# Convolution, stepwise-trained MLP weights, local attention and two-axis scan

A Trainium2 kernel in raw Bass, and a series of changes to it. Each change is traced through the code, then its result is given.

Five engine programs run side by side in one block and are ordered only by hand-written semaphores. The core is a loop of `NS` = 16 trips in which PE runs a small two-layer network and its backward pass, ScalarE evaluates the activations and evicts PSUM, and DVE and Pool do the elementwise work. Weight gradients accumulate in PSUM: `momentum(0)` and `momentum(1)` share banks 0 and 1, `momentum(2)` and `momentum(3)` share banks 2 and 3. In each trip DVE adds that momentum to a decayed weight copy (`qe`, `q10`) that Pool made in the trip before (in the first trip an initial copy), then scales the momentum with `mom_scale`, after which PE adds new gradients. The gradients are matmuls over 32-partition row tiles, and PE waits on its own `pe_round` count wherever a different row tile is about to write a bank.

## The inputs

The reference program's inputs, by name, type and shape:

~~~text
x: float32 [8, 16, 16, 64]
L0_conv_weight: float32 [144, 16, 16]
L0_conv_bias: float32 [16, 16]
L0_conv_gamma: float32 [16]
L0_conv_beta: float32 [16]
L0_conv_alpha: float32 [1]
L1_conv_Wq: float32 [64, 64]
L1_conv_Wk: float32 [64, 64]
L1_conv_Wv: float32 [64, 64]
L1_conv_w_lr: float32 [64]
L1_conv_w_forget: float32 [64]
L1_conv_w_eta: float32 [64]
L1_conv_w1_0: float32 [64, 128]
L1_conv_w2_0: float32 [128, 64]
L1_conv_w1_1: float32 [64, 128]
L1_conv_w2_1: float32 [128, 64]
L2_conv_W_qkv: float32 [192, 64]
L3_conv_in_w: float32 [64, 192]
L3_conv_in_b: float32 [192]
L3_conv_out_w: float32 [64, 64]
L3_conv_out_b: float32 [64]
L3_conv_gamma: float32 [64]
L3_conv_beta: float32 [64]
~~~

## The kernel

This version passes the check below. Parts that the changes do not touch are left out, as marked.

~~~python
from contextlib import ExitStack
import numpy as np
import concourse.bass as bass
from concourse import mybir
F32 = mybir.dt.float32
BF16 = mybir.dt.bfloat16
ALU = mybir.AluOpType
ACT = mybir.ActivationFunctionType
AX_X = mybir.AxisListType.X
B, H, W, C = 8, 16, 16, 64
BH, J = 2, 4
HW = H * W
POS = J * HW
NT = 2 * POS
P = 128
E1 = 128
NS = H
TOK = B * W
NK = 9
PADW = H + 6
NHD = 8
BANK = 512
GEPS = 1e-5
GC = 0.044715
GS = float(np.sqrt(2.0 / np.pi))
EXP_PARTS = ((0, 4), (4, NK))
NORM_BANK = (7, 7, 5)
UP_BANKS = ((0, 1, 3, 7), (0, 1, 2, 3))
POOL_SET = {"zero": 1, "inv512": 2, "xpad": 3, "bd": 5, "kv": 7, "scan": 11}
MOMENTUM = ((0, BANK // 2), (0, 0), (2, BANK // 2), (2, 0))
GRAD_SCALE = 2.0 / (W * C)
MAX_LR = 0.1
CONST_COLS = {}
def _const_layout():
    at = 0
    for name, width in (("ident", P), ("pair_half", P), ("sum16", P), ("ones64", P), ("dup64", P),
                        ("center", C), ("center_t", P), ("half_sel", 2 * P), ("tok_sel", J * P), ("gate_scale", 2),
                        ("eps", 1), ("head_sum", 2 * 32)):
        CONST_COLS[name] = (at, at + width)
        at += width
    return at
NCONST = _const_layout()
PARAM_COLS = {}
def _param_layout():
    at = 0
    for name, width in (("conv_bias", 2), ("conv_gamma", 2), ("conv_beta", 2), ("conv_alpha", 1), ("wk", P), ("wv", P),
                        ("wq", P), ("gates", 6), ("mats_e", 3 * C), ("w1_0", E1), ("attn_q", P),
                        ("attn_k", P), ("attn_v", P), ("scan_w", 3 * P), ("scan_b", 3), ("out_w", P), ("out_b", 1),
                        ("ln_gamma", 1), ("ln_beta", 1)):
        PARAM_COLS[name] = (at, at + width)
        at += width
    return at
NPARAM = _param_layout()
def conv_attn_scan_kernel(nc, xs_d, band_d, const_d, param_d, out_d):
    ctx = ExitStack()
    with ctx:
        def sb(name, shape):
            return ctx.enter_context(nc.sbuf_tensor(name, shape, F32))
        sems = {}
        def sem(name):
            if name not in sems:
                sems[name] = ctx.enter_context(nc.semaphore(name))
            return sems[name]
        ps = ctx.enter_context(nc.psum_tensor("ps", [P, 8, BANK], F32))
# ... lines 65 to 67 left out
        def cst(name, rows=P):
            a, b = CONST_COLS[name]
            return const[0:rows, a:b]
        def par(name):
            a, b = PARAM_COLS[name]
            return param[:, a:b]
        ident = cst("ident")
        def carve(arena):
            at = [0]
            def take(*dims):
                n = int(np.prod(dims))
                flat = arena[:, at[0]:at[0] + n]
                at[0] += n
                if len(dims) == 1:
                    return flat
                names = "abc"[:len(dims)]
                return flat.rearrange(f"p ({' '.join(names)}) -> p {' '.join(names)}", **dict(zip(names, dims)))
            return take
# ... lines 86 to 132 left out
        dz0_tok = mem_cols(P)
        dh_tok = mem_cols(P)
        mem_cols(BANK + 2 * P)
        zero = sb("zero", [P, BANK])
        zero_bf = zero[:, 0:BANK // 2].bitcast(BF16)
        act_u = sb("act_u", [P, 2, P])
        z_sq = sb("z_sq", [P, 2, P])
# ... lines 140 to 170 left out
        def momentum(m, pairs=slice(0, 2)):
            bank, col = MOMENTUM[m]
            return ps[:, bank + pairs.start:bank + pairs.stop, col:col + BANK // 2]
        def two_banks(buf):
            return buf.rearrange("p (b n) -> p b n", b=2)
        th1 = ps[:, 4, P:2 * P]
        def acc_half(i):
            return slice(i * POS // 2, (i + 1) * POS // 2)
        ROW = W * (H + 1)
# ... lines 180 to 201 left out
        NWC = 4
        def seq_w(buf, lo, hi):
            return buf[:, :].rearrange("p (b w s) -> p b s w", w=W, s=H + 1)[:, lo:hi, 1:H + 1, :]
        def seq_b(buf, n):
            return buf[:, :].rearrange("p (w h s) -> p s h w", w=W, h=H)[:, 1 + 2 * n:3 + 2 * n]
        def seqs_b(buf, wc):
            n = W // NWC * H * (B + 1)
            return buf[:, wc * n:(wc + 1) * n]
        def bhw(ap, n=B):
            return ap.rearrange("p (b h w) -> p b h w", b=n, h=H)
        def shifted(buf, n):
            dy, dx = 3 * (n // 3), 3 * (n % 3)
            return buf[:, :, dy:dy + H, dx:dx + W]
        block = ctx.enter_context(nc.Block())
        @block.sync
        def _(sp):
            sp.dma_start(xs[:, :, :], xs_d).then_inc(sem("x_in"), 16)
            sp.dma_start(const[:, :], const_d).then_inc(sem("const_in"), 16)
            sp.dma_start(band[:, :], band_d).then_inc(sem("band_in"), 16)
            sp.dma_start(param[:, :], param_d).then_inc(sem("param_in"), 16)
            for q, half_ready in enumerate(("xo_ready", "xo_last")):
                sp.wait_ge(sem(half_ready), 1)
                sp.dma_start(out_d[:, q, :, :], xo[:, q, :, :]).then_inc(sem("out_done"), 16)
            sp.wait_ge(sem("out_done"), 32)
        @block.gpsimd
        def _(pool):
            pool.memset(zero[:, :], 0.0).then_inc(sem("pool_set"), 1)
            pool.memset(inv512[:, :], 1.0 / 512.0).then_inc(sem("pool_set"), 1)
            pool.memset(xpad[:, :, :, :], 0.0).then_inc(sem("pool_set"), 1)
            pool.memset(k_all[:, :], 0.0).then_inc(sem("pool_set"), 1)
            pool.memset(v_neg[:, :], 0.0).then_inc(sem("pool_set"), 1)
            pool.memset(kpad[:, :, :, :], 0.0).then_inc(sem("pool_set"), 1)
            pool.memset(vpad[:, :, :, :], 0.0).then_inc(sem("pool_set"), 1)
            pool.wait_ge(sem("const_in"), 16)
            pool.sem_inc(sem("pool_past"), 1)
            with pool.Fori(0, NS) as t:
                def kept_part(m, new):
                    pool.wait_ge(sem(new), t + 1)
                    pool.sem_inc(sem("pool_past"), 1)
                    pool.tensor_tensor(qe[:, m, :].rearrange("p (b d) -> p b d", b=8),
                                       we[:, m, :].rearrange("p (b d) -> p b d", b=8),
                                       keep_e[:, bass.ts(t, 8)].unsqueeze(2).broadcast_to([P, 8, C]),
                                       ALU.mult).then_inc(sem("kept_" + new), 1)
                def slope_factor(i, squared, ready, done):
                    pool.wait_ge(sem(squared), t + 1)
                    pool.sem_inc(sem("pool_past"), 1)
                    pool.tensor_scalar(z_e[:, i, :], z_sq[:, i, :], 6.0 * GC * GS, 2.0 * GS, ALU.mult, ALU.add).then_inc(sem("pool_link"), 1)
                    pool.wait_ge(sem(ready), t + 1)
                    pool.wait_ge(sem("pool_link"), 5 * t + 3 * i + 1)
                    pool.tensor_tensor(z_f[:, i, :], z_e[:, i, :], act_u[:, i, :], ALU.mult).then_inc(sem("pool_link"), 1)
                    pool.wait_ge(sem("pool_link"), 5 * t + 3 * i + 2)
                    pool.sem_inc(sem("pool_past"), 1)
                    pool.tensor_scalar(z_g[:, i, :], z_f[:, i, :], -1.0, None, ALU.add).then_inc(sem(done), 1)
                kept_part(1, "w11_new")
                pool.wait_ge(sem("w10_new"), 2 * t + 2)
                pool.sem_inc(sem("pool_past"), 1)
                pool.tensor_tensor(q10[:, :].rearrange("p (j e) -> p j e", j=J), w10[:, :].rearrange("p (j e) -> p j e", j=J),
                                   keep_d[:, bass.ts(t, J)].unsqueeze(2).broadcast_to([P, J, E1]),
                                   ALU.mult).then_inc(sem("kept_w10_new"), 1)
                slope_factor(0, "z0_sq", "u0_ready", "factor0")
                pool.wait_ge(sem("tanh0"), t + 1)
                pool.sem_inc(sem("pool_past"), 1)
                pool.tensor_scalar(z_t0[:, 1, :], z_t0[:, 0, :], -1.0, None, ALU.add).then_inc(sem("pool_link"), 1)
                pool.wait_ge(sem("factor0"), t + 1)
                pool.wait_ge(sem("pool_link"), 5 * t + 3)
                pool.tensor_tensor(z_p[:, 0, :], z_t0[:, 1, :], z_g[:, 0, :], ALU.mult).then_inc(sem("slope0"), 1)
                pool.wait_ge(sem("slope0"), t + 1)
                slope_factor(1, "z1_sq", "u1_ready", "factor1")
                kept_part(0, "w20_new")
                kept_part(2, "w21_new")
            def separators(buf, length):
                pool.memset(buf[:, :].rearrange("p (n s) -> p n s", s=length + 1)[:, :, 0], 0.0).then_inc(sem("pool_set"), 1)
            pool.wait_ge(sem("hf_done"), 2)
            separators(lam, H)
            separators(inp, H)
            for n in range(1, NK, 2):
                pool.wait_ge(sem("pv_ready"), n + 1)
                if n > 1:
                    pool.wait_ge(sem("odd_sum"), n // 2)
                pool.tensor_tensor(prod[0], prod[0], prod[1 + n // 2 % 2], ALU.add).then_inc(sem("odd_sum"), 1)
            pool.wait_ge(sem("pv_ready"), NK + 1)
            pool.tensor_tensor(xc[:, acc_half(0)], acc[:, acc_half(0)], xc[:, acc_half(0)], ALU.add).then_inc(sem("x3_ready"), 1)
            pool.wait_ge(sem("pv_ready"), NK + 2)
            separators(lam_b, B)
            separators(inp_b, B)
            def scan_input(n):
                pool.wait_ge(sem("silu"), n + 1)
                pool.wait_ge(sem("lam_ready"), 2 * n + 2)
                pool.tensor_tensor(seq_w(inp, 2 * n, 2 * n + 2), bhw(rest)[:, 2 * n:2 * n + 2], bhw(silu)[:, 2 * n:2 * n + 2],
                                   ALU.mult).then_inc(sem("inp_ready"), 1)
            def both_along_h(n):
                cols = slice(2 * n * ROW, 2 * (n + 1) * ROW)
                pool.wait_ge(sem("scan_w"), n + 1)
                pool.tensor_tensor(sw[:, cols], sw[:, cols], rw[:, cols], ALU.add).then_inc(sem("pool_sum"), 1)
# ... lines 296 to 307 left out
        def _(act):
            act.preload_act_table_set("sqrt_and_others")
            act.wait_ge(sem("x_in"), 16)
            act.activation(sq[:, :, :], xs[:, :, :], ACT.Square).then_inc(sem("sq0"), 1)
            act.wait_ge(sem("const_in"), 16)
            act.wait_ge(sem("gvar0"), 1)
            act.activation(gst[:, 3, :], gst[:, 2, :], ACT.Sqrt, bias=cst("eps")).then_inc(sem("gstd0"), 1)
# ... lines 315 to 352 left out
            with act.Fori(0, NS) as t:
                def hidden(i, done, ready, squared):
                    act.wait_ge(sem(done), t + 1)
                    act.activation(act_u[:, i, :], ps[:, 4, P * i:P * i + P], ACT.Gelu_apprx_tanh).then_inc(sem(ready), 1)
                    act.activation(z_sq[:, i, :], ps[:, 4, P * i:P * i + P], ACT.Square).then_inc(sem(squared), 1)
                def tanh(i, out, y, th):
                    act.wait_ge(sem(y), t + 1)
                    act.activation(out, z_y[:, i, :], ACT.Tanh, scale=GS * GC).then_inc(sem(th), 1)
                def turned(m, tp, cp, scale=1.0):
                    act.wait_ge(sem(tp), t + 1)
                    act.activation(wd[:, m, :], ps[:, 6, :], ACT.Copy, scale=scale).then_inc(sem(cp), 1)
                def evicted(out, bank, col, done, ready):
                    act.wait_ge(sem(done), t + 1)
                    act.activation(out, ps[:, bank, col:col + P], ACT.Copy).then_inc(sem(ready), 1)
                hidden(0, "z0_done", "u0_ready", "z0_sq")
                turned(1, "w11_tp", "w11_d")
# ... lines 369 to 380 left out
                act.activation(tok_raw[:, 0:3, :], ps[:, 7, 0:3 * P].rearrange("p (s n) -> p s n", s=3), ACT.Copy)\
                   .then_inc(sem("tok_raw"), 1)
                evicted(dh_tok[:, :], 6, 0, "dh1_tp", "dh_tok")
                act.activation(k_now[:, :], k_all[:, bass.ds(t * P + P, P)], ACT.Copy).then_inc(sem("k_now"), 1)
            act.wait_ge(sem("wm_tp"), 1)
# ... lines 386 to 403 left out
            def spread_heads(n, slot):
                if n >= 2:
                    act.wait_ge(sem("att_tp"), n - 1)
                act.activation(attx[n % 2][:, :].rearrange("p (h d) -> p h d", d=C // NHD),
                               psf[:, 6 * BANK + slot * P:6 * BANK + (slot + 1) * P].unsqueeze(2).broadcast_to([P, P, C // NHD]),
                               ACT.Copy).then_inc(sem("attx_ready"), 1)
# ... lines 410 to 438 left out
            def root(q):
                act.wait_ge(sem("yvar"), 2 * q + 2)
                act.activation(yv[:, q * B:(q + 1) * B], yv[:, q * B:(q + 1) * B], ACT.Sqrt, scale=1.0 / C, bias=cst("eps"))\
                   .then_inc(sem("ystd"), 1)
# ... lines 443 to 450 left out
        def _(dve):
            linked = [0]
            def link(ins):
                linked[0] += 1
                ins.then_inc(sem("dve_link"), 1)
                dve.wait_ge(sem("dve_link"), linked[0])
# ... lines 457 to 461 left out
            def group_cols(row):
                return gst[:, row, :].rearrange("p (b g) -> p b g", b=B).unsqueeze(3).broadcast_to([P, B, C // 2, 2])
            def inner(q):
                return xpad[:, q, :, 1:C + 1].rearrange("p b (g k) -> p b g k", k=2)
            dve.wait_ge(sem("pool_set"), POOL_SET["xpad"])
            def less_mean(q):
                return dve.tensor_tensor(inner(q), xs[:, q, :].rearrange("p (b g k) -> p b g k", b=B, k=2), group_cols(0), ALU.subtract)
# ... lines 469 to 532 left out
            group_norm(0)
            for m, new in ((1, "w11_new"), (0, "w20_new"), (2, "w21_new")):
                dve.tensor_copy(qe[:, m, :].rearrange("p (b d) -> p b d", b=8),
                                par("mats_e")[:, m * C:(m + 1) * C].unsqueeze(1).broadcast_to([P, 8, C])).then_inc(sem("kept_" + new), 1)
# ... lines 537 to 560 left out
            for i, buf in ((0, eta_d), (1, keep_d)):
                dve.tensor_copy(buf[:, :].rearrange("p (t j) -> p j t", t=NS),
                                ps[:, 1, 256 + 64 * i:320 + 64 * i].rearrange("p (j t) -> p j t", j=J))
            dve.tensor_copy(lrn[:, :], ps[:, 1, 384:384 + NS]).then_inc(sem("coef_ready"), 1)
            dve.wait_ge(sem("kq_norm"), 2)
            link(dve.tensor_scalar(q_inv[:, :], q_inv[:, :], 1e-12, None, ALU.max))
            link(dve.reciprocal(q_inv[:, :], q_inv[:, :]))
            dve.tensor_copy(hf[:, :].rearrange("p (n c) -> p n c", c=C),
                            q_inv[:, :].unsqueeze(2).broadcast_to([P, 2 * J * BH, C])).then_inc(sem("q_spread"), 1)
            dve.wait_ge(sem("coef_ready"), 1)
            for grad in ("g10", "g21", "g11", "g20"):
                dve.wait_ge(sem(grad), 1)
            def updated(m, new, grad, count):
                dve.wait_ge(sem(grad), count)
                dve.wait_ge(sem("kept_" + new), count)
                dve.tensor_tensor(two_banks(we[:, m, :]), momentum(m), two_banks(qe[:, m, :]), ALU.add).then_inc(sem(new), 1)
            def updated_w10(half, count):
                dve.wait_ge(sem("g10"), count)
                dve.wait_ge(sem("kept_w10_new"), count)
                cols = slice(half * BANK // 2, (half + 1) * BANK // 2)
                dve.tensor_tensor(w10[:, cols], momentum(3, slice(half, half + 1)), q10[:, cols], ALU.add).then_inc(sem("w10_new"), 1)
            with dve.Fori(0, NS) as t:
                def mom_scale(m):
                    v = momentum(m)
                    if m < 3:
                        v = v.rearrange("p b (i d) -> p b i d", d=C)
                        eta = eta_e[:, bass.ts(t, 8)].rearrange("p (b i) -> p b i", b=2).unsqueeze(3).broadcast_to([P, 2, 4, C])
                    else:
                        v = v.rearrange("p b (i e) -> p b i e", e=E1)
                        eta = eta_d[:, bass.ts(t, J)].rearrange("p (b i) -> p b i", b=2).unsqueeze(3).broadcast_to([P, 2, 2, E1])
                    dve.tensor_tensor(v, v, eta, ALU.mult).then_inc(sem("scaled"), 1)
                def arg(i, squared, y):
                    dve.wait_ge(sem(squared), t + 1)
                    dve.scalar_tensor_tensor(z_y[:, i, :], z_sq[:, i, :], 1.0 / GC, ps[:, 4, P * i:P * i + P], ALU.add, ALU.mult)\
                       .then_inc(sem(y), 1)
                updated_w10(0, t + 1)
                updated_w10(1, t + 1)
                updated(1, "w11_new", "g20", t + 1)
                updated(0, "w20_new", "g20", t + 1)
                arg(0, "z0_sq", "y0")
                updated(2, "w21_new", "g21", t + 1)
                mom_scale(1)
                mom_scale(2)
                arg(1, "z1_sq", "y1")
                mom_scale(3)
                dve.wait_ge(sem("factor1"), t + 1)
                dve.wait_ge(sem("tanh1"), t + 1)
                dve.scalar_tensor_tensor(z_p[:, 1, :], th1, -1.0, z_g[:, 1, :], ALU.add, ALU.mult).then_inc(sem("slope1"), 1)
                dve.wait_ge(sem("slope1"), t + 1)
                dve.wait_ge(sem("du1_done"), t + 1)
                dve.scalar_tensor_tensor(dz1[:, :], z_p[:, 1, :], -2.0, ps[:, 5, 2 * P:3 * P], ALU.add, ALU.mult).then_inc(sem("dz1_ready"), 1)
                mom_scale(0)
                dve.wait_ge(sem("tok_raw"), t + 1)
                dve.wait_ge(sem("du0_done"), t + 1)
                dve.scalar_tensor_tensor(dz0_tok[:, :], tok_raw[:, 2, :], -2.0, ps[:, 5, 3 * P:4 * P], ALU.add, ALU.mult)\
                   .then_inc(sem("dz0_ready"), 1)
            updated_w10(0, NS + 1)
            updated_w10(1, NS + 1)
            updated(1, "w11_new", "g20", NS + 1)
            updated(0, "w20_new", "g20", NS + 1)
            updated(2, "w21_new", "g21", NS + 1)
            dve.wait_ge(sem("qraw"), 1)
            dve.wait_ge(sem("inv_tp"), 2)
            dve.tensor_tensor(qt[:, :], qraw[:, :], psf[:, 4 * BANK:6 * BANK], ALU.mult).then_inc(sem("qt_ready"), 1)
            dve.wait_ge(sem("w11_new"), NS + 1)
            dve.wait_ge(sem("w20_new"), NS + 1)
            link(dve.tensor_reduce(wms[:, 0:2, :], we[:, 0:2, :].rearrange("p m (b d) -> p m d b", b=8), AX_X, ALU.add))
            dve.tensor_scalar(w11s[:, :, :], wms[:, 1, :].unsqueeze(1).broadcast_to([P, 2, C]), 1.0 / B, None, ALU.mult)
            dve.tensor_scalar(wme[:, 0, :], wms[:, 0, :], 1.0 / B, None, ALU.mult).then_inc(sem("wm_sum"), 1)
            dve.wait_ge(sem("w21_new"), NS + 1)
            link(dve.tensor_reduce(wms[:, 2, :], we[:, 2, :].rearrange("p (b d) -> p d b", b=8), AX_X, ALU.add))
            dve.tensor_scalar(wme[:, 2, :], wms[:, 2, :], 1.0 / B, None, ALU.mult).then_inc(sem("wm_sum"), 1)
            dve.wait_ge(sem("hf_done"), 1)
            dve.tensor_tensor(hf[:, :], psf[:, 4 * BANK:6 * BANK], qt[:, :], ALU.add).then_inc(sem("hf_ready"), 1)
            dve.wait_ge(sem("hf_ready"), 1)
            link(dve.tensor_tensor(xh[:, :], xc[:, :], hf[:, :], ALU.add))
            dve.wait_ge(sem("hf_done"), 2)
            link(dve.tensor_tensor(xc[:, :], psf[:, 6 * BANK:8 * BANK], xh[:, :], ALU.add))
            group_norm(1)
            dve.tensor_scalar(wout[0:C, :], par("out_w")[0:C, 0:C], par("ln_gamma")[0:C], None, ALU.mult).then_inc(sem("wout"), 1)
            dve.wait_ge(sem("pool_set"), POOL_SET["kv"] - 1)
            dve.wait_ge(sem("aqkv_done"), 1)
            dve.tensor_copy(kpad[:, :, 3:3 + H, 3:3 + W], bhw(psf[:, 2 * BANK:4 * BANK], J)).then_inc(sem("ak_ready"), 1)
            dve.wait_ge(sem("ak_ready"), 1)
            dve.wait_ge(sem("aqkv_done"), 2)
            def gate_chunk(wc):
                n = W // NWC
                dve.wait_ge(sem("og_ready"), 4)
                dve.wait_ge(sem("sum_done"), wc + 1)
                dve.tensor_tensor(bhw(tot)[:, :, :, wc * n:(wc + 1) * n],
                                  ps[:, 4 + wc, :].rearrange("p (b w h) -> p b h w", b=B, w=n),
                                  bhw(og[:, :])[:, :, :, wc * n:(wc + 1) * n], ALU.mult).then_inc(sem("tot_ready"), 1)
# ... lines 653 to 663 left out
            def att_cols_of(n):
                return psf[:, n % 3 * 2 * BANK:(n % 3 + 1) * 2 * BANK]
            def times_v(n):
                dve.wait_ge(sem("att_tp"), n + 1)
                if n >= 5 and n % 2:
                    dve.wait_ge(sem("odd_sum"), n // 2 - 1)
                if n >= 6 and n % 2 == 0:
                    dve.wait_ge(sem("even_sum"), n // 2 - 2)
                out = prod[1 + n // 2 % 2] if n % 2 else acc if n == 2 else prod[3] if n else prod[0]
                dve.tensor_tensor(bhw(out, J), bhw(att_cols_of(n), J), shifted(vpad, n), ALU.mult).then_inc(sem("pv_ready"), 1)
            def add_even(n):
                dve.wait_ge(sem("pv_ready"), n + 1)
                if n > 4:
                    dve.wait_ge(sem("even_sum"), n // 2 - 2)
                dve.tensor_tensor(acc[:, :], acc[:, :], prod[3], ALU.add).then_inc(sem("even_sum"), 1)
# ... lines 679 to 705 left out
            def silu_chunk(n):
                cols = slice(n * BANK, (n + 1) * BANK)
                dve.wait_ge(sem("sig_ready"), n + 1)
                dve.scalar_tensor_tensor(silu[:, cols], ps[:, 4 + n, :], par("scan_b")[:, 1:2], sig_i[:, cols], ALU.add, ALU.mult)\
                   .then_inc(sem("silu"), 1)
            def scan_along_h(n):
                rows = slice(2 * n * ROW, 2 * (n + 1) * ROW)
                dve.wait_ge(sem("lam_ready"), 2 * n + 1)
                dve.wait_ge(sem("inp_ready"), n + 1)
                dve.tensor_tensor_scan(sw[:, rows], lam[:, rows], inp[:, rows], 0.0, ALU.mult, ALU.add)
                dve.tensor_tensor_scan(rw[:, rows][:, ::-1], lam[:, rows][:, ::-1], inp[:, rows][:, ::-1], 0.0, ALU.mult, ALU.add)\
                   .then_inc(sem("scan_w"), 1)
# ... lines 718 to 747 left out
        def _(pe):
            def keep_warm(bank, n):
                for _ in range(n):
                    pe.matmul(ps[:, bank, :], zero_bf[:, 0:P], zero_bf[:, :], start=True, stop=True)
            pe.wait_ge(sem("pool_set"), POOL_SET["zero"])
            keep_warm(0, 7)
# ... lines 754 to 762 left out
            pe.wait_ge(sem("band_in"), 16)
            pe.wait_ge(sem("const_in"), 16)
            for m in range(2):
                for q in range(2):
# ... lines 767 to 772 left out
            pe.wait_ge(sem("csum"), 1)
            pe.matmul(ps[:, 2, 0:4], cst("sum16"), csum[:, :, :].rearrange("p s m -> p (s m)"), start=True, stop=True)\
              .then_inc(sem("cgroup"), 1)
            keep_warm(4, 18)
# ... lines 777 to 784 left out
            def norm_group(n):
                pe.wait_ge(sem("npart"), n + 1)
                pe.matmul(ps[:, NORM_BANK[n], 0:2 * J], cst("pair_half"), nsm[:, 6:8, :].rearrange("p s j -> p (s j)"), start=True, stop=True)\
                  .then_inc(sem("ngroup"), 1)
            norm_group(0)
            keep_warm(0, 6)
            pe.wait_ge(sem("param_in"), 16)
            def normalised(n, half):
                pe.wait_ge(sem("xn_ready"), n * J + (half + 1) * J // 2)
            def project(bank, w, src, norm=None):
                for n in range(2):
                    if norm is not None:
                        normalised(norm, n)
                    mm = pe.matmul(ps[:, bank + n, :], w, src[:, n * BANK:(n + 1) * BANK], start=True, stop=True)
                return mm
            for n in range(2):
                normalised(0, n)
                mm = pe.matmul(ps[0:6, n, :], par("gates"), xn[:, n * BANK:(n + 1) * BANK], start=True, stop=True)
            mm.then_inc(sem("gate_done"), 1)
            project(2, par("wk"), xn).then_inc(sem("kq_done"), 1)
            project(4, par("wq"), xn).then_inc(sem("kq_done"), 1)
            pe.wait_ge(sem("gate_sig"), 1)
            def square_sums(col):
                for i in range(2 * J):
                    mm = pe.matmul(ps[:, 0, col + BH * i:col + BH * i + BH], sq[:, i // J, (i % J) * P:(i % J + 1) * P],
                                   cst("ones64")[:, 0:P:64], start=True, stop=True)
                return mm
            def turn_all(at, src):
                for i in range(2 * J):
                    mm = pe.transpose(psf[:, at * BANK + i * P:at * BANK + (i + 1) * P], src[:, i * P:(i + 1) * P], ident)
                return mm
# ... lines 816 to 823 left out
            for i, gate in ((0, 2), (1, 1)):
                for b2 in range(BH):
                    r = 3 * b2 + gate
                    pe.matmul(ps[:, 1, 128 * i + 64 * b2:128 * i + 64 * b2 + 64], const[0:6, r:r + 1].broadcast_to([6, P]),
                              vals[:, :], start=True, stop=True)
                pe.matmul(ps[:, 1, 256 + 64 * i:320 + 64 * i], cst("half_sel", 6)[:, i * P:(i + 1) * P], vals[:, :], start=True, stop=True)
            for j in range(J):
                mm = pe.matmul(ps[:, 1, 384:384 + NS], cst("tok_sel", 6)[:, j * P:(j + 1) * P], vals[:, j * NS:(j + 1) * NS],
# ... lines 832 to 838 left out
            pe.wait_ge(sem("kbd_ready"), 1)
            for bank, grad in ((2, "g10"), (3, "g21"), (0, "g11"), (1, "g20")):
                if bank == 0:
                    pe.wait_ge(sem("kq_norm"), 2)
                    pe.wait_ge(sem("coef_ready"), 1)
                pe.matmul(ps[:, bank, :], zero_bf[:, 0:P], zero_bf[:, :], start=True, stop=True).then_inc(sem(grad), 1)
            pe.wait_ge(sem("v_ready"), 2)
            pe.wait_ge(sem("qraw"), 1)
            pe.wait_ge(sem("pool_set"), POOL_SET["bd"])
            with pe.Fori(0, NS) as t:
                def by_halves(bank, col, w, x, pairs=range(J)):
                    for j in pairs:
                        for h in range(2):
                            mm = pe.matmul(ps[64 * h:64 * h + 64, bank, col + 32 * j:col + 32 * j + 32],
                                           w[:, P * j + 64 * h:P * j + 64 * h + 64], x[:, 32 * j:32 * j + 32], start=True, stop=True)
                    return mm
                def by_image(bank, col, w, x):
                    for j in range(J):
                        for g in range(BH):
                            n = 32 * j + W * g
                            mm = pe.matmul(ps[64 * g:64 * g + 64, bank, col + n:col + n + W], w[:, P * j + 64 * g:P * j + 64 * g + 64],
                                           x[:, n:n + W], start=False, stop=True, skip_group_check=True)
                    return mm
                def begin(bank, col, x):
                    pe.matmul(ps[:, bank, col:col + P], ident, x, start=True, stop=False, skip_group_check=True)
                def turn(bank, col, x):
                    return pe.transpose(ps[:, bank, col:col + P], x, ident)
                def turn_weights(m):
                    for j in range(J):
                        mm = turn(6, P * j, we[:, m, P * j:P * j + P])
                    return mm
                def gradient(m, j, left, right):
                    bank, col = MOMENTUM[m]
                    col += P * (j % 2)
                    return pe.matmul(ps[:, bank + j // 2, col:col + P], left[32 * j:32 * j + 32, :], right[32 * j:32 * j + 32, :],
                                     start=False, stop=False, skip_group_check=True)
                pe.wait_ge(sem("k_now"), t + 1)
                pe.wait_ge(sem("w10_new"), 2 * t + 1)
                by_halves(4, 0, w10, k_now, (0, 1))
                pe.wait_ge(sem("w10_new"), 2 * t + 2)
                by_halves(4, 0, w10, k_now, (2, 3)).then_inc(sem("z0_done"), 1)
                pe.wait_ge(sem("w11_new"), t + 1)
                turn_weights(1).then_inc(sem("w11_tp"), 1)
                begin(5, 0, k_now[:, :])
                turn(7, 3 * P, k_now[:, :])
                pe.wait_ge(sem("w20_new"), t + 1)
                pe.wait_ge(sem("u0_ready"), t + 1)
                by_image(5, 0, we[:, 0, :], act_u[:, 0, :]).then_inc(sem("h1_ps"), 1)
                turn(7, 0, act_u[:, 0, :])
                pe.wait_ge(sem("w11_d"), t + 1)
                pe.wait_ge(sem("w21_new"), t + 1)
                turn_weights(2).then_inc(sem("w21_tp"), 1)
                pe.wait_ge(sem("y0"), t + 1)
                pe.wait_ge(sem("h1_ready"), t + 1)
                by_halves(4, P, wd[:, 1, :], h1bd).then_inc(sem("z1_done"), 1)
                turn(7, P, h1bd[:, :])
                begin(5, P, v_neg[:, bass.ts(t, P)])
                pe.matmul(ps[:, 5, P:2 * P], ident, h1bd[:, :], start=False, stop=False, skip_group_check=True)
                pe.wait_ge(sem("u1_ready"), t + 1)
                by_image(5, P, we[:, 2, :], act_u[:, 1, :]).then_inc(sem("h2_ps"), 1)
                pe.wait_ge(sem("w21_d"), t + 1)
                turn_weights(0).then_inc(sem("w20_tp"), 1)
                pe.wait_ge(sem("r_ready"), t + 1)
                by_halves(5, 2 * P, wd[:, 2, :], rbd).then_inc(sem("du1_done"), 1)
                turn(7, 2 * P, rbd[:, :]).then_inc(sem("lr_tp"), 1)
                pe.wait_ge(sem("slope1"), t + 1)
                begin(4, 3 * P, rbd[:, :])
                pe.wait_ge(sem("dz1_ready"), t + 1)
                by_image(4, 3 * P, we[:, 1, :], dz1).then_inc(sem("dh1_ps"), 1)
                pe.wait_ge(sem("tok_lr"), t + 1)
                turn(7, 0, act_u[:, 1, :])
                turn(7, P, dz1[:, :])
                pe.wait_ge(sem("slope0"), t + 1)
                turn(7, 2 * P, z_p[:, 0, :]).then_inc(sem("raw_tp"), 1)
                pe.wait_ge(sem("w20_d"), t + 1)
                pe.wait_ge(sem("dh1_ready"), t + 1)
                for j in range(J):
                    mm = pe.matmul(ps[32 * j:32 * j + 32, 5, 3 * P:4 * P], dhbd[:, 32 * j:32 * j + 32], wd[:, 0, P * j:P * j + P],
                                   start=True, stop=True)
                mm.then_inc(sem("du0_done"), 1)
                turn(6, 0, dhbd[:, :]).then_inc(sem("dh1_tp"), 1)
                u0_lr, h1_lr, r_lr, k_lr = (tok_lr[:, i, :] for i in range(4))
                u1_raw, dz1_raw = tok_raw[:, 0, :], tok_raw[:, 1, :]
                pe.wait_ge(sem("tok_raw"), t + 1)
                pe.wait_ge(sem("scaled"), 4 * t + 4)
                gradient(1, 0, dz1_raw, h1_lr)
                gradient(1, 2, dz1_raw, h1_lr)
                gradient(2, 1, u1_raw, r_lr)
                gradient(2, 3, u1_raw, r_lr).then_inc(sem("pe_round"), 1)
                pe.wait_ge(sem("pe_round"), 2 * t + 1)
                gradient(1, 1, dz1_raw, h1_lr)
                gradient(1, 3, dz1_raw, h1_lr).then_inc(sem("g11"), 1)
                gradient(2, 0, u1_raw, r_lr)
                gradient(2, 2, u1_raw, r_lr).then_inc(sem("g21"), 1)
                pe.wait_ge(sem("dz0_ready"), t + 1)
                pe.wait_ge(sem("dh_tok"), t + 1)
                gradient(3, 0, k_lr, dz0_tok)
                gradient(3, 2, k_lr, dz0_tok)
                gradient(0, 1, u0_lr, dh_tok)
                gradient(0, 3, u0_lr, dh_tok).then_inc(sem("pe_round"), 1)
                pe.wait_ge(sem("pe_round"), 2 * t + 2)
                gradient(3, 1, k_lr, dz0_tok)
                gradient(3, 3, k_lr, dz0_tok).then_inc(sem("g10"), 1)
                gradient(0, 0, u0_lr, dh_tok)
                gradient(0, 2, u0_lr, dh_tok).then_inc(sem("g20"), 1)
            pe.wait_ge(sem("w10_new"), 2 * NS + 2)
            for j in range(J):
                mm = pe.matmul(ps[:, 6, 0:E1], cst("dup64"), w10[:, j * E1:(j + 1) * E1], start=(j == 0), stop=(j == J - 1))
            mm.then_inc(sem("wm_tp"), 1)
            pe.wait_ge(sem("q_spread"), 1)
            turn_all(4, hf).then_inc(sem("inv_tp"), 1)
            pe.wait_ge(sem("wm_ready"), 1)
            pe.wait_ge(sem("qt_ready"), 1)
            def up(w, src, i):
                for n in range(4):
                    bh, half = n // 2, n % 2
                    if i:
                        pe.wait_ge(sem("uf_ready"), 4 * i)
                    pe.matmul(ps[:, UP_BANKS[i][n], :], w[64 * bh:64 * bh + 64, :], src[64 * bh:64 * bh + 64, half * BANK:(half + 1) * BANK],
                              start=True, stop=True).then_inc(sem("zf_done"), 1)
            def down(w, bank, i):
                for n in range(4):
                    bh, half = n // 2, n % 2
                    pe.wait_ge(sem("uf_ready"), 4 * i + n + 1)
                    mm = pe.matmul(ps[64 * bh:64 * bh + 64, bank + half, :], w, uf[:, n * BANK:(n + 1) * BANK], start=True, stop=True)
                mm.then_inc(sem("hf_done"), 1)
            pe.wait_ge(sem("w11_new"), NS + 1)
            pe.wait_ge(sem("w20_new"), NS + 1)
            pe.wait_ge(sem("w21_new"), NS + 1)
            up(w10m, qt, 0)
            pe.wait_ge(sem("wm_sum"), 1)
            pe.transpose(ps[:, 6, 0:E1], w11s[:, :, :].rearrange("p g d -> p (g d)"), ident).then_inc(sem("wm_tp"), 1)
            down(wme[:, 0, :], 4, 0)
# ... lines 972 to 993 left out
            def turn_probs(slot, src):
                return pe.transpose(psf[:, 6 * BANK + slot * P:6 * BANK + (slot + 1) * P], src, ident)
# ... lines 996 to 1019 left out
            pe.wait_ge(sem("wout"), 1)
            pe.matmul(ps[:, 4, 0:C], cst("center_t", C), wout[0:C, :], start=True, stop=True)
            pe.matmul(ps[:, 4, C:2 * C], par("ln_beta")[0:C].broadcast_to([C, P]), par("out_w")[0:C, 0:C], start=True, stop=False)
            pe.matmul(ps[:, 4, C:2 * C], par("out_b")[0:C].broadcast_to([C, P]), cst("ident", C)[:, 0:C], start=False, stop=True)\
              .then_inc(sem("xrow_tp"), 1)
            keep_warm(0, 5)
            def feature(f, n, bank):
                bh, half = n // 2, n % 2
                pe.matmul(ps[:, bank, :], par("scan_w")[64 * bh:64 * bh + 64, f * P:(f + 1) * P],
                          xn[64 * bh:64 * bh + 64, half * BANK:(half + 1) * BANK], start=True, stop=True).then_inc(sem("feat_done"), 1)
            for n in range(4):
                if n < 2:
# ... lines 1032 to 1047 left out
            for wc in range(NWC):
                pe.matmul(ps[:, 4 + wc, :], zero_bf[:, 0:P], zero_bf[:, :], start=True, stop=False)
            for bp in range(B // 2):
                pe.wait_ge(sem("pool_sum"), bp + 1)
                for wc in range(NWC):
                    pe.matmul(ps[:, 4 + wc, bp * BANK // 4:(bp + 1) * BANK // 4], ident,
                              sw[:, :].rearrange("p (b w s) -> p b w s", b=B, w=W)[:, 2 * bp:2 * bp + 2, wc * n:(wc + 1) * n, 1:],
                              start=False, stop=False)
            for wc in range(NWC):
                if wc < NWC - 2:
# ... lines 1058 to 1060 left out
                pe.matmul(ps[:, 4 + wc, :], ident, seqs_b(fb, wc).rearrange("p (n s) -> p s n", s=B + 1)[:, 1:, :],
                          start=False, stop=True).then_inc(sem("sum_done"), 1)
            pe.wait_ge(sem("og_ready"), 4)
            pe.wait_ge(sem("tot_ready"), NWC)
            for q in range(2):
                for b in range(B):
                    i = q * B + b
                    mm = pe.matmul(psf[:, i * P:(i + 1) * P], tot[:, (2 * b + q) * P:(2 * b + q + 1) * P], cm[:, :], start=True, stop=True)
                    if b % 4 == 3:
                        mm.then_inc(sem("out_mm"), 1)
def _constants():
    c = np.zeros((P, NCONST), np.float32)
    def put(name, value):
        a, b = CONST_COLS[name]
        v = np.asarray(value, np.float32).reshape(-1, b - a)
        c[:v.shape[0], a:b] = v
# ... lines 1077 to 1103 left out
def _block_diag(m):
    out = np.zeros((2 * m.shape[0], 2 * m.shape[1]), np.float32)
    out[:m.shape[0], :m.shape[1]] = m
    out[m.shape[0]:, m.shape[1]:] = m
    return out
def kernel(x, L0_conv_weight, L0_conv_bias, L0_conv_gamma, L0_conv_beta, L0_conv_alpha, L1_conv_Wq, L1_conv_Wk, L1_conv_Wv,
# ... lines 1110 to 1121 left out
    def put(name, value):
        a, b = PARAM_COLS[name]
        blk[:, a:b] = np.asarray(value).reshape(P, b - a)
    def rows16(v):
        return np.repeat(np.asarray(v).reshape(2, 8), 16, axis=1).T
    def twice(m):
        return np.concatenate([np.asarray(m)] * 2, axis=0)
# ... lines 1129 to 1150 left out
    arrays = {"xs": np.ascontiguousarray(xs.reshape(P, 2, BANK)), "band": band.reshape(P, -1), "const": _constants(), "param": blk}
    nc = bacc.Bacc("TRN2", target_bir_lowering=False, num_devices=1)
    args = [nc.dram_tensor(n, a.shape, F32, kind="ExternalInput").ap() for n, a in arrays.items()]
    out = nc.dram_tensor("out", (P, 2, J, P), F32, kind="ExternalOutput").ap()
# ... lines 1155 to 1159 left out
~~~

## The check

Each version is built for the chip and then run in the instruction-level simulator with its race detector on. The run must end, and the outputs must be finite and agree with the reference within bounds. A version can fail by a data race (a PSUM bank conflict among them), a semaphore race, a deadlock, NaN or inf, wrong values, a read of memory that it has not written, or a refusal by the build. The simulator fills memory that was never written with NaN and refuses most reads of bytes that still belong to an earlier tile.

## Change 1, to the kernel above

~~~diff
--- before.py
+++ after.py
@@ -593,9 +593,9 @@
                     dve.wait_ge(sem(squared), t + 1)
                     dve.scalar_tensor_tensor(z_y[:, i, :], z_sq[:, i, :], 1.0 / GC, ps[:, 4, P * i:P * i + P], ALU.add, ALU.mult)\
                        .then_inc(sem(y), 1)
+                updated(1, "w11_new", "g11", t + 1)
                 updated_w10(0, t + 1)
                 updated_w10(1, t + 1)
-                updated(1, "w11_new", "g20", t + 1)
                 updated(0, "w20_new", "g20", t + 1)
                 arg(0, "z0_sq", "y0")
                 updated(2, "w21_new", "g21", t + 1)
@@ -614,9 +614,9 @@
                 dve.wait_ge(sem("du0_done"), t + 1)
                 dve.scalar_tensor_tensor(dz0_tok[:, :], tok_raw[:, 2, :], -2.0, ps[:, 5, 3 * P:4 * P], ALU.add, ALU.mult)\
                    .then_inc(sem("dz0_ready"), 1)
+            updated(1, "w11_new", "g11", NS + 1)
             updated_w10(0, NS + 1)
             updated_w10(1, NS + 1)
-            updated(1, "w11_new", "g20", NS + 1)
             updated(0, "w20_new", "g20", NS + 1)
             updated(2, "w21_new", "g21", NS + 1)
             dve.wait_ge(sem("qraw"), 1)
@@ -872,6 +872,8 @@
                     col += P * (j % 2)
                     return pe.matmul(ps[:, bank + j // 2, col:col + P], left[32 * j:32 * j + 32, :], right[32 * j:32 * j + 32, :],
                                      start=False, stop=False, skip_group_check=True)
+                def whole_array(bank):
+                    pe.matmul(ps[:, bank, 0:16], zero_bf[:, 0:P], zero_bf[:, 0:16], start=False, stop=False, skip_group_check=True)
                 pe.wait_ge(sem("k_now"), t + 1)
                 pe.wait_ge(sem("w10_new"), 2 * t + 1)
                 by_halves(4, 0, w10, k_now, (0, 1))
@@ -924,23 +926,25 @@
                 gradient(1, 0, dz1_raw, h1_lr)
                 gradient(1, 2, dz1_raw, h1_lr)
                 gradient(2, 1, u1_raw, r_lr)
-                gradient(2, 3, u1_raw, r_lr).then_inc(sem("pe_round"), 1)
-                pe.wait_ge(sem("pe_round"), 2 * t + 1)
+                gradient(2, 3, u1_raw, r_lr)
+                whole_array(0)
                 gradient(1, 1, dz1_raw, h1_lr)
                 gradient(1, 3, dz1_raw, h1_lr).then_inc(sem("g11"), 1)
                 gradient(2, 0, u1_raw, r_lr)
                 gradient(2, 2, u1_raw, r_lr).then_inc(sem("g21"), 1)
                 pe.wait_ge(sem("dz0_ready"), t + 1)
-                pe.wait_ge(sem("dh_tok"), t + 1)
                 gradient(3, 0, k_lr, dz0_tok)
                 gradient(3, 2, k_lr, dz0_tok)
-                gradient(0, 1, u0_lr, dh_tok)
-                gradient(0, 3, u0_lr, dh_tok).then_inc(sem("pe_round"), 1)
-                pe.wait_ge(sem("pe_round"), 2 * t + 2)
+                whole_array(2)
                 gradient(3, 1, k_lr, dz0_tok)
                 gradient(3, 3, k_lr, dz0_tok).then_inc(sem("g10"), 1)
+                pe.wait_ge(sem("dh_tok"), t + 1)
+                pe.wait_ge(sem("w11_new"), t + 2)
                 gradient(0, 0, u0_lr, dh_tok)
-                gradient(0, 2, u0_lr, dh_tok).then_inc(sem("g20"), 1)
+                gradient(0, 2, u0_lr, dh_tok)
+                whole_array(0)
+                gradient(0, 1, u0_lr, dh_tok)
+                gradient(0, 3, u0_lr, dh_tok).then_inc(sem("g20"), 1)
             pe.wait_ge(sem("w10_new"), 2 * NS + 2)
             for j in range(J):
                 mm = pe.matmul(ps[:, 6, 0:E1], cst("dup64"), w10[:, j * E1:(j + 1) * E1], start=(j == 0), stop=(j == J - 1))
~~~

The change updates `we[:, 1]` first on `g11`, swaps the `pe_round` handshakes for zero-adding `whole_array` matmuls, and makes PE wait for `w11_new` before its `gradient(0, ...)` matmuls. Two things are to be checked: whether `whole_array` keeps different row tiles from writing one PSUM bank together, and whether `w11_new` can reach `t + 2` without anything PE issues after that wait.

`gradient(1, 0, dz1_raw, h1_lr)` takes its stationary operand from partitions 0-31 and writes columns 0-127 of bank 0. `gradient(1, 1, dz1_raw, h1_lr)` takes partitions 32-63 and writes columns 128-255 of that bank. Between them stand three gradients in banks 1, 2 and 3 and `whole_array(0)`, which raises no semaphore; the `pe_round` wait is gone. The Trainium skill's PSUM page forbids different row tiles writing one bank together and leaves the synchronisation to software. It gives a full-array matmul no such role, so the two writes to bank 0 are unordered in the first trip.

`w11_new` rises once per `updated(1, "w11_new", "g11", ...)`, so `t + 2` is DVE's next trip, or its call after the loop. That call needs `g11` and `kept_w11_new` at `t + 2`, behind `tok_raw` and `du0_done` at `t + 1`. All rest on PE lines above the wait, so this place holds. The unordered row tiles remain, and they are a bank collision.

Verdict: it fails with a data race.

Result: the version failed with a data race.

~~~text
PsumBankConflict: PSUM bank conflict (core 0): PE WRITE(ps) and the earlier PE WRITE(ps) both use PSUM bank 0, partitions 0-31, and nothing orders them: the earlier instruction is PE instruction #217 and engine PE is only synchronized with PE instructions through #211. PSUM collision: two Tensor Engine matmuls from different row tiles (stationary operands at SBUF partitions 0 and 32, tiling mode 32x128) write the same PSUM bank quadrant (partitions 0-127 and 0-127) without ordering. The PE array runs different row tiles of one tiling mode concurrently; on trn2 this is NRT error 1004 (PSUM_COLLISION) at 4 or more fp32 columns per matmul and silently wrong sums at 1-2 columns. Order the two with a semaphore wait, or put them on different banks. (neuron-cc's scheduler fences such pairs, in a pass concourse does not run; Tile serializes the accesses to each PSUM bank.)
[cut]
~~~

## Change 2, to the kernel above

This one passes the check and is taken as given; a later change starts from it.

~~~diff
--- before.py
+++ after.py
@@ -233,11 +233,10 @@
             pool.memset(kpad[:, :, :, :], 0.0).then_inc(sem("pool_set"), 1)
             pool.memset(vpad[:, :, :, :], 0.0).then_inc(sem("pool_set"), 1)
             pool.wait_ge(sem("const_in"), 16)
-            pool.sem_inc(sem("pool_past"), 1)
+            pool.wait_ge(sem("coef_ready"), 1)
             with pool.Fori(0, NS) as t:
                 def kept_part(m, new):
                     pool.wait_ge(sem(new), t + 1)
-                    pool.sem_inc(sem("pool_past"), 1)
                     pool.tensor_tensor(qe[:, m, :].rearrange("p (b d) -> p b d", b=8),
                                        we[:, m, :].rearrange("p (b d) -> p b d", b=8),
                                        keep_e[:, bass.ts(t, 8)].unsqueeze(2).broadcast_to([P, 8, C]),
~~~

## Change 3, on top of change 2

This one passes the check and is taken as given; a later change starts from it.

~~~diff
--- before.py
+++ after.py
@@ -237,19 +237,18 @@
             with pool.Fori(0, NS) as t:
                 def kept_part(m, new):
                     pool.wait_ge(sem(new), t + 1)
+                    pool.sem_inc(sem("pool_past"), 1)
                     pool.tensor_tensor(qe[:, m, :].rearrange("p (b d) -> p b d", b=8),
                                        we[:, m, :].rearrange("p (b d) -> p b d", b=8),
                                        keep_e[:, bass.ts(t, 8)].unsqueeze(2).broadcast_to([P, 8, C]),
                                        ALU.mult).then_inc(sem("kept_" + new), 1)
                 def slope_factor(i, squared, ready, done):
                     pool.wait_ge(sem(squared), t + 1)
-                    pool.sem_inc(sem("pool_past"), 1)
                     pool.tensor_scalar(z_e[:, i, :], z_sq[:, i, :], 6.0 * GC * GS, 2.0 * GS, ALU.mult, ALU.add).then_inc(sem("pool_link"), 1)
                     pool.wait_ge(sem(ready), t + 1)
                     pool.wait_ge(sem("pool_link"), 5 * t + 3 * i + 1)
                     pool.tensor_tensor(z_f[:, i, :], z_e[:, i, :], act_u[:, i, :], ALU.mult).then_inc(sem("pool_link"), 1)
                     pool.wait_ge(sem("pool_link"), 5 * t + 3 * i + 2)
-                    pool.sem_inc(sem("pool_past"), 1)
                     pool.tensor_scalar(z_g[:, i, :], z_f[:, i, :], -1.0, None, ALU.add).then_inc(sem(done), 1)
                 kept_part(1, "w11_new")
                 pool.wait_ge(sem("w10_new"), 2 * t + 2)
@@ -259,7 +258,6 @@
                                    ALU.mult).then_inc(sem("kept_w10_new"), 1)
                 slope_factor(0, "z0_sq", "u0_ready", "factor0")
                 pool.wait_ge(sem("tanh0"), t + 1)
-                pool.sem_inc(sem("pool_past"), 1)
                 pool.tensor_scalar(z_t0[:, 1, :], z_t0[:, 0, :], -1.0, None, ALU.add).then_inc(sem("pool_link"), 1)
                 pool.wait_ge(sem("factor0"), t + 1)
                 pool.wait_ge(sem("pool_link"), 5 * t + 3)
@@ -871,6 +869,8 @@
                     col += P * (j % 2)
                     return pe.matmul(ps[:, bank + j // 2, col:col + P], left[32 * j:32 * j + 32, :], right[32 * j:32 * j + 32, :],
                                      start=False, stop=False, skip_group_check=True)
+                def whole_array(bank):
+                    pe.matmul(ps[:, bank, 0:16], zero_bf[:, 0:P], zero_bf[:, 0:16], start=False, stop=False, skip_group_check=True)
                 pe.wait_ge(sem("k_now"), t + 1)
                 pe.wait_ge(sem("w10_new"), 2 * t + 1)
                 by_halves(4, 0, w10, k_now, (0, 1))
~~~

## Change 4, to the kernel above

~~~diff
--- before.py
+++ after.py
@@ -254,13 +254,13 @@
                     pool.tensor_scalar(z_g[:, i, :], z_f[:, i, :], -1.0, None, ALU.add).then_inc(sem(done), 1)
                 kept_part(1, "w11_new")
                 pool.wait_ge(sem("w10_new"), 2 * t + 2)
-                pool.sem_inc(sem("pool_past"), 1)
+                pool.wait_ge(sem("coef_ready"), 1)
                 pool.tensor_tensor(q10[:, :].rearrange("p (j e) -> p j e", j=J), w10[:, :].rearrange("p (j e) -> p j e", j=J),
                                    keep_d[:, bass.ts(t, J)].unsqueeze(2).broadcast_to([P, J, E1]),
                                    ALU.mult).then_inc(sem("kept_w10_new"), 1)
                 slope_factor(0, "z0_sq", "u0_ready", "factor0")
                 pool.wait_ge(sem("tanh0"), t + 1)
-                pool.sem_inc(sem("pool_past"), 1)
+                pool.wait_ge(sem("coef_ready"), 1)
                 pool.tensor_scalar(z_t0[:, 1, :], z_t0[:, 0, :], -1.0, None, ALU.add).then_inc(sem("pool_link"), 1)
                 pool.wait_ge(sem("factor0"), t + 1)
                 pool.wait_ge(sem("pool_link"), 5 * t + 3)
~~~

The change replaces the `pool_past` increments before the `q10` multiply and the `z_t0` operation with waits on `coef_ready`. Two things are to be checked: whether `coef_ready` reaches 1 independently of Pool's loop and stays there through every iteration, and whether the `q10` and `z_t0` operations remain ordered after the `w10_new` and `tanh0` counts they need.

`coef_ready` rises on DVE's copy into `lrn`, ahead of DVE's loop. In Pool's loop `kept_part(1, "w11_new")` comes before either new wait, and it needs `w11_new` at 1, which DVE raises behind its own `dve.wait_ge(sem("coef_ready"), 1)`. So `coef_ready` is already 1 when Pool first reaches the `q10` line. The counts run on across trips, as `2 * t + 2` inside the loop and `2 * NS + 2` after it show, and a `wait_ge` consumes nothing. The two waits pass in all 16 trips.

`pool.wait_ge(sem("w10_new"), 2 * t + 2)` still stands above the `q10` multiply. `updated_w10` raises `w10_new` once per half, so `2 * t + 2` means both halves of trip `t`. DVE reads `q10` in those same two additions, so Pool's rewrite follows the reads too. `pool.wait_ge(sem("tanh0"), t + 1)` still stands above the `z_t0` operation. A replaced `sem_inc` held nothing back, no printed line waits for `pool_past`, and the results leave by `kept_w10_new` and `pool_link`, both untouched.

Verdict: it passes the check.

Result: the version passed the check.

## Change 5, to the kernel above

~~~diff
--- before.py
+++ after.py
@@ -244,13 +244,13 @@
                                        ALU.mult).then_inc(sem("kept_" + new), 1)
                 def slope_factor(i, squared, ready, done):
                     pool.wait_ge(sem(squared), t + 1)
-                    pool.sem_inc(sem("pool_past"), 1)
+                    pool.wait_ge(sem("coef_ready"), 1)
                     pool.tensor_scalar(z_e[:, i, :], z_sq[:, i, :], 6.0 * GC * GS, 2.0 * GS, ALU.mult, ALU.add).then_inc(sem("pool_link"), 1)
                     pool.wait_ge(sem(ready), t + 1)
                     pool.wait_ge(sem("pool_link"), 5 * t + 3 * i + 1)
                     pool.tensor_tensor(z_f[:, i, :], z_e[:, i, :], act_u[:, i, :], ALU.mult).then_inc(sem("pool_link"), 1)
                     pool.wait_ge(sem("pool_link"), 5 * t + 3 * i + 2)
-                    pool.sem_inc(sem("pool_past"), 1)
+                    pool.wait_ge(sem("coef_ready"), 1)
                     pool.tensor_scalar(z_g[:, i, :], z_f[:, i, :], -1.0, None, ALU.add).then_inc(sem(done), 1)
                 kept_part(1, "w11_new")
                 pool.wait_ge(sem("w10_new"), 2 * t + 2)
~~~

The change replaces both `pool_past` increments in `slope_factor` with waits on `coef_ready`. Two things are to be checked: whether the `z_e` and `z_g` operations still start only after their `squared` and `pool_link` counts are reached, and whether `coef_ready` is at least 1 at each new wait without depending on `factor0` or `factor1`.

`pool.wait_ge(sem(squared), t + 1)` stays in front of `z_e`, and the wait on `pool_link` at `5 * t + 3 * i + 2` stays in front of `z_g`; the new waits come after them and before the operation. Per trip `pool_link` rises on `z_e` and `z_f` for `i` = 0, on the `z_t0` operation, and on `z_e` and `z_f` for `i` = 1. That makes `5 * t + 2` and `5 * t + 5` when the respective `z_f` is written, the very counts that `z_g` waits for. Both operations keep their order, since a second wait can only add to it, and no printed line waits for the dropped `pool_past` counts.

`coef_ready` rises on DVE's copy into `lrn` before DVE's loop. Pool comes to `slope_factor(0, ...)` only past `w11_new` at 1 and `w10_new` at 2, which DVE raises behind its own wait on `coef_ready`. `factor1` is a wait inside DVE's loop and `factor0` a wait of Pool after `z_g`, both later than that increment. The count never falls, so each new wait passes at once.

Verdict: it passes the check.

Result: the version passed the check.

## Change 6, on top of change 4

~~~diff
--- before.py
+++ after.py
@@ -254,13 +254,11 @@
                     pool.tensor_scalar(z_g[:, i, :], z_f[:, i, :], -1.0, None, ALU.add).then_inc(sem(done), 1)
                 kept_part(1, "w11_new")
                 pool.wait_ge(sem("w10_new"), 2 * t + 2)
-                pool.wait_ge(sem("coef_ready"), 1)
                 pool.tensor_tensor(q10[:, :].rearrange("p (j e) -> p j e", j=J), w10[:, :].rearrange("p (j e) -> p j e", j=J),
                                    keep_d[:, bass.ts(t, J)].unsqueeze(2).broadcast_to([P, J, E1]),
                                    ALU.mult).then_inc(sem("kept_w10_new"), 1)
                 slope_factor(0, "z0_sq", "u0_ready", "factor0")
                 pool.wait_ge(sem("tanh0"), t + 1)
-                pool.wait_ge(sem("coef_ready"), 1)
                 pool.tensor_scalar(z_t0[:, 1, :], z_t0[:, 0, :], -1.0, None, ALU.add).then_inc(sem("pool_link"), 1)
                 pool.wait_ge(sem("factor0"), t + 1)
                 pool.wait_ge(sem("pool_link"), 5 * t + 3)
~~~

The change removes Pool's `coef_ready` waits before the `q10` multiply and the `z_t0` operation, leaving the `w10_new` and `tanh0` waits directly in front. Two things are to be checked: whether `w10_new` at `2 * t + 2` orders the DVE writes of `keep_d` and `w10` before the `q10` multiply, and whether `tanh0` alone orders the write of `z_t0[:, 0, :]` before its read.

`updated_w10(0, t + 1)` and `updated_w10(1, t + 1)` each write half of `w10` and raise `w10_new` once, so `2 * t + 2` stands for both halves of trip `t`. `keep_d` is filled by a DVE `tensor_copy` ahead of the `lrn` copy that raises `coef_ready`. DVE waits for `coef_ready` before its loop and its queue is strict FIFO, so the first `w10_new` already lies behind `keep_d`. Pool's wait for `w10_new` therefore carries both writes, and the removed wait asked for a count that this one implies.

`tanh` attaches its increment to the `ACT.Tanh` activation itself, and Pool waits for `tanh0` at `t + 1` directly above its read of `z_t0[:, 0, :]`. `coef_ready` concerns the coefficient copies and never covered that buffer. The overwrite in the next trip is held as well: it needs `y0`, hence `z0_sq` and `z0_done`, which PE issues after waiting for `slope0`, raised by the `z_p` operation behind `pool_link` at `5 * t + 3`. Both places stay ordered.

Verdict: it passes the check.

Result: the version passed the check.

## Change 7, to the kernel above

~~~diff
--- before.py
+++ after.py
@@ -232,7 +232,7 @@
             pool.memset(v_neg[:, :], 0.0).then_inc(sem("pool_set"), 1)
             pool.memset(kpad[:, :, :, :], 0.0).then_inc(sem("pool_set"), 1)
             pool.memset(vpad[:, :, :, :], 0.0).then_inc(sem("pool_set"), 1)
-            pool.wait_ge(sem("const_in"), 16)
+            pool.wait_ge(sem("coef_ready"), 1)
             pool.sem_inc(sem("pool_past"), 1)
             with pool.Fori(0, NS) as t:
                 def kept_part(m, new):
~~~

The change makes Pool wait on `coef_ready` instead of `const_in` before its loop, keeping the `pool_past` increment that follows. Two things are to be checked: whether DVE can raise `coef_ready` needing nothing from Pool beyond the `pool_set` memsets, and whether every later Pool access that relied on `const_in` is ordered after that DMA through `coef_ready`.

Pool's loop opens with a wait for `w11_new` at 1. DVE raises that count only in its loop, behind `dve.wait_ge(sem("coef_ready"), 1)`, and `coef_ready` itself rises on the `lrn` copy before that loop. So in the kernel above `coef_ready` is reached while Pool has run nothing of its loop. What the early stages take from Pool is `pool_set`, for instance 1 for `zero` on PE and 3 for `xpad` on DVE, and the seven memsets in front of the loop stand above the changed wait. No printed line waits for `pool_past`, whose increment now comes later. No circle arises.

PE passes `pe.wait_ge(sem("const_in"), 16)` before its `band` matmuls, and later its matmuls on `cst("tok_sel", 6)` write columns 384 to 399 of bank 1. DVE's `lrn` copy reads those columns and carries `coef_ready`. The passing kernel already orders that read after the matmuls, so `coef_ready` at 1 implies that the constants have landed. Pool's loop itself reads `we`, `w10`, `keep_e`, `keep_d`, `act_u` and the `z_` buffers. Everything once behind `const_in` is still behind it.

Verdict: it passes the check.

Result: the version passed the check.

## Change 8, on top of change 3

~~~diff
--- before.py
+++ after.py
@@ -237,27 +237,30 @@
             with pool.Fori(0, NS) as t:
                 def kept_part(m, new):
                     pool.wait_ge(sem(new), t + 1)
-                    pool.sem_inc(sem("pool_past"), 1)
+                    pool.wait_ge(sem("coef_ready"), 1)
                     pool.tensor_tensor(qe[:, m, :].rearrange("p (b d) -> p b d", b=8),
                                        we[:, m, :].rearrange("p (b d) -> p b d", b=8),
                                        keep_e[:, bass.ts(t, 8)].unsqueeze(2).broadcast_to([P, 8, C]),
                                        ALU.mult).then_inc(sem("kept_" + new), 1)
                 def slope_factor(i, squared, ready, done):
                     pool.wait_ge(sem(squared), t + 1)
+                    pool.wait_ge(sem("coef_ready"), 1)
                     pool.tensor_scalar(z_e[:, i, :], z_sq[:, i, :], 6.0 * GC * GS, 2.0 * GS, ALU.mult, ALU.add).then_inc(sem("pool_link"), 1)
                     pool.wait_ge(sem(ready), t + 1)
                     pool.wait_ge(sem("pool_link"), 5 * t + 3 * i + 1)
                     pool.tensor_tensor(z_f[:, i, :], z_e[:, i, :], act_u[:, i, :], ALU.mult).then_inc(sem("pool_link"), 1)
                     pool.wait_ge(sem("pool_link"), 5 * t + 3 * i + 2)
+                    pool.wait_ge(sem("coef_ready"), 1)
                     pool.tensor_scalar(z_g[:, i, :], z_f[:, i, :], -1.0, None, ALU.add).then_inc(sem(done), 1)
                 kept_part(1, "w11_new")
                 pool.wait_ge(sem("w10_new"), 2 * t + 2)
-                pool.sem_inc(sem("pool_past"), 1)
+                pool.wait_ge(sem("coef_ready"), 1)
                 pool.tensor_tensor(q10[:, :].rearrange("p (j e) -> p j e", j=J), w10[:, :].rearrange("p (j e) -> p j e", j=J),
                                    keep_d[:, bass.ts(t, J)].unsqueeze(2).broadcast_to([P, J, E1]),
                                    ALU.mult).then_inc(sem("kept_w10_new"), 1)
                 slope_factor(0, "z0_sq", "u0_ready", "factor0")
                 pool.wait_ge(sem("tanh0"), t + 1)
+                pool.wait_ge(sem("coef_ready"), 1)
                 pool.tensor_scalar(z_t0[:, 1, :], z_t0[:, 0, :], -1.0, None, ALU.add).then_inc(sem("pool_link"), 1)
                 pool.wait_ge(sem("factor0"), t + 1)
                 pool.wait_ge(sem("pool_link"), 5 * t + 3)
@@ -590,9 +593,9 @@
                     dve.wait_ge(sem(squared), t + 1)
                     dve.scalar_tensor_tensor(z_y[:, i, :], z_sq[:, i, :], 1.0 / GC, ps[:, 4, P * i:P * i + P], ALU.add, ALU.mult)\
                        .then_inc(sem(y), 1)
+                updated(1, "w11_new", "g11", t + 1)
                 updated_w10(0, t + 1)
                 updated_w10(1, t + 1)
-                updated(1, "w11_new", "g20", t + 1)
                 updated(0, "w20_new", "g20", t + 1)
                 arg(0, "z0_sq", "y0")
                 updated(2, "w21_new", "g21", t + 1)
@@ -611,9 +614,9 @@
                 dve.wait_ge(sem("du0_done"), t + 1)
                 dve.scalar_tensor_tensor(dz0_tok[:, :], tok_raw[:, 2, :], -2.0, ps[:, 5, 3 * P:4 * P], ALU.add, ALU.mult)\
                    .then_inc(sem("dz0_ready"), 1)
+            updated(1, "w11_new", "g11", NS + 1)
             updated_w10(0, NS + 1)
             updated_w10(1, NS + 1)
-            updated(1, "w11_new", "g20", NS + 1)
             updated(0, "w20_new", "g20", NS + 1)
             updated(2, "w21_new", "g21", NS + 1)
             dve.wait_ge(sem("qraw"), 1)
@@ -919,27 +922,31 @@
                 u0_lr, h1_lr, r_lr, k_lr = (tok_lr[:, i, :] for i in range(4))
                 u1_raw, dz1_raw = tok_raw[:, 0, :], tok_raw[:, 1, :]
                 pe.wait_ge(sem("tok_raw"), t + 1)
-                pe.wait_ge(sem("scaled"), 4 * t + 4)
+                pe.wait_ge(sem("scaled"), 4 * t + 2)
                 gradient(1, 0, dz1_raw, h1_lr)
                 gradient(1, 2, dz1_raw, h1_lr)
                 gradient(2, 1, u1_raw, r_lr)
-                gradient(2, 3, u1_raw, r_lr).then_inc(sem("pe_round"), 1)
-                pe.wait_ge(sem("pe_round"), 2 * t + 1)
+                gradient(2, 3, u1_raw, r_lr)
+                whole_array(0)
                 gradient(1, 1, dz1_raw, h1_lr)
                 gradient(1, 3, dz1_raw, h1_lr).then_inc(sem("g11"), 1)
                 gradient(2, 0, u1_raw, r_lr)
                 gradient(2, 2, u1_raw, r_lr).then_inc(sem("g21"), 1)
+                pe.wait_ge(sem("scaled"), 4 * t + 3)
                 pe.wait_ge(sem("dz0_ready"), t + 1)
-                pe.wait_ge(sem("dh_tok"), t + 1)
                 gradient(3, 0, k_lr, dz0_tok)
                 gradient(3, 2, k_lr, dz0_tok)
-                gradient(0, 1, u0_lr, dh_tok)
-                gradient(0, 3, u0_lr, dh_tok).then_inc(sem("pe_round"), 1)
-                pe.wait_ge(sem("pe_round"), 2 * t + 2)
+                whole_array(2)
                 gradient(3, 1, k_lr, dz0_tok)
                 gradient(3, 3, k_lr, dz0_tok).then_inc(sem("g10"), 1)
+                pe.wait_ge(sem("scaled"), 4 * t + 4)
+                pe.wait_ge(sem("dh_tok"), t + 1)
+                pe.wait_ge(sem("w11_new"), t + 2)
                 gradient(0, 0, u0_lr, dh_tok)
-                gradient(0, 2, u0_lr, dh_tok).then_inc(sem("g20"), 1)
+                gradient(0, 2, u0_lr, dh_tok)
+                whole_array(0)
+                gradient(0, 1, u0_lr, dh_tok)
+                gradient(0, 3, u0_lr, dh_tok).then_inc(sem("g20"), 1)
             pe.wait_ge(sem("w10_new"), 2 * NS + 2)
             for j in range(J):
                 mm = pe.matmul(ps[:, 6, 0:E1], cst("dup64"), w10[:, j * E1:(j + 1) * E1], start=(j == 0), stop=(j == J - 1))
~~~

The change replaces Pool's remaining `pool_past` increments with `coef_ready` waits and adds others, updates `we[:, 1]` on `g11`, replaces `pe_round` with `whole_array`, and splits PE's `scaled` wait. Two things are to be checked: whether `mom_scale(0)` is kept apart from the `gradient(1, ...)` writes in banks 0 and 1, and whether `whole_array` separates row tiles writing one bank.

DVE issues `mom_scale(1)`, `mom_scale(2)`, `mom_scale(3)` and `mom_scale(0)` in that order, each raising `scaled` once, so `4 * t + 2` covers only the first two. `mom_scale(0)` rewrites columns 256-511 of banks 0 and 1, right after `dz1`. PE has `dz1_ready` from the instruction in front of it, `tok_raw` from ScalarE's copy of bank 7, and now `scaled` at `4 * t + 2`. It then runs `gradient(1, 0, ...)` on columns 0-127 of bank 0. The wait for `4 * t + 4` comes only before `gradient(0, 0, ...)`. In trip 0 both engines can be in bank 0 at once. By the Trainium skill's PSUM page any two engines in one bank and quadrant collide, disjoint columns included.

`whole_array(0)` is a second fault: `gradient(1, 0, ...)` from partitions 0-31 and `gradient(1, 1, ...)` from partitions 32-63 write bank 0 with no semaphore between them. It is met later, because `gradient(1, 0, ...)`, the first of that pair, already collides with `mom_scale(0)`.

Verdict: it fails with a data race.

Result: the version failed with a data race.

~~~text
PsumBankConflict: PSUM bank conflict (core 0): PE WRITE(ps) and the earlier DVE WRITE(ps) both use PSUM bank 0, partitions 0-31, and nothing orders them: the earlier instruction is DVE instruction #81 and engine PE is only synchronized with DVE instructions through #80. Two engines may not access one 2048-byte PSUM bank within the same 32-partition quadrant at the same time, reads included and whether or not their bytes overlap (here partitions 0-127 on DVE and 0-127 on PE): the bank is one single-ported RAM per partition and the hardware does not arbitrate. On trn2 the NEFF runs to completion and NRT reports TRAINIUM_NC_ERROR_TYPE_PSUM_COLLISION (NRT_EXEC_COMPLETED_WITH_ERR, code 1004), a colliding read can return corrupted data and a colliding Activation or DVE write is mostly dropped; measured for every pairing of a PE write, an Activation read or write and a DVE read or write in one block, clean across quadrants and across banks. Order the two with a semaphore wait, or put them on different banks. (neuron-cc's scheduler fences such pairs, in a pass concourse does not run; Tile serializes the accesses to each PSUM bank.)
[cut]
~~~
